# A change to a kernel

A Trainium2 kernel in raw Bass. Each change is traced through the code before it is run; then its result is given, and at the end why.

## The inputs

From the reference program:

~~~python
kernel_name = 'mk_conv_preact_d4_conv_nhwc16_r4_50ad56'
~~~

The reference program's inputs, by name, type and shape:

~~~text
x: float32 [4, 128, 128, 16]
L0_conv_h0: float32 [16, 16, 1, 1]
L0_conv_numerators: float32 [4, 16, 16, 8, 8]
L0_conv_denumerator: float32 [16, 16, 8, 8]
L1_conv_Wq: float32 [8, 8, 16, 4096]
L1_conv_bq: float32 [4096]
L1_conv_Wk: float32 [8, 8, 16, 4096]
L1_conv_bk: float32 [4096]
L1_conv_Wv: float32 [8, 8, 16, 4096]
L1_conv_bv: float32 [4096]
L1_conv_ln_scale: float32 [16]
L1_conv_ln_bias: float32 [16]
L1_conv_Wout: float32 [8, 8, 64, 1024]
L1_conv_bout: float32 [1024]
L2_conv_filters: float32 [3, 3, 16, 16]
L2_conv_bias: float32 [16]
L3_conv_h0: float32 [16, 16, 1, 1]
L3_conv_numerators: float32 [4, 16, 16, 8, 8]
L3_conv_denumerator: float32 [16, 16, 8, 8]
~~~

## The kernel

This version passes the check below. Parts that the changes do not touch are left out, as marked.

~~~python
from contextlib import ExitStack
import numpy as np
import concourse.bass as bass
from concourse import mybir
ALU = mybir.AluOpType
ACT = mybir.ActivationFunctionType
AX = mybir.AxisListType
F32 = mybir.dt.float32
def allocators(nc, ctx, prefix):
    sems = []
    def clear():
        nc.clear_and_free_semaphores(sems)
        nc.all_engine_barrier()
    ctx.callback(clear)
    def sb(name, shape, dt=F32):
        return ctx.enter_context(nc.sbuf_tensor(prefix + name, shape, dt))
    def ps(name, shape):
        return ctx.enter_context(nc.psum_tensor(prefix + name, shape, F32))
    def sem(name):
        sems.append(nc.alloc_semaphore(name=prefix + name))
        return sems[-1]
    return sb, ps, sem
L, FW, B, C = 128, 64, 4, 16
# ... lines 24 to 98 left out
GROUPS = L // 4
# ... lines 100 to 111 left out
def build_filters(nc, io, image, spare, tables, stage, lags, stored, scratch, const):
# ... lines 113 to 118 left out
    KB, PIECES = L // 8, 8
    with ExitStack() as ctx:
        sb, ps, sem = allocators(nc, ctx, "f_")
# ... lines 122 to 127 left out
        ident_0, average, fwd_w, stats, groups = tables
# ... lines 129 to 136 left out
        raw = early[:, 0:512].rearrange("p (t n) -> p t n", t=8)
# ... lines 138 to 150 left out
        tables_in, stats_ready = sem("tables_in"), sem("stats_ready")
# ... lines 152 to 171 left out
        def _(sp):
# ... lines 173 to 189 left out
            def store(pair, jp, piece):
# ... lines 191 to 193 left out
            def step(pair, jp):
# ... lines 195 to 257 left out
        def _(pe):
# ... lines 259 to 280 left out
            def step(q, k, chunks, chunks_before):
# ... lines 282 to 305 left out
        def _(act):
# ... lines 307 to 337 left out
            def step(pair, jp, chunks):
# ... lines 339 to 366 left out
        def _(dve):
# ... lines 368 to 409 left out
            def step(q):
# ... lines 411 to 468 left out
KB, RING, NEAR = L // 2 // LAGS, 4, 11
EVEN, ODD, SUM = range(3)
EARLY = 2
def filter_tensor(nc, name):
    return nc.sbuf_tensor(name, [128, RING, 3, C, 2, 4 * KB], F32)
# ... lines 474 to 477 left out
def tables_tensors(sb):
    return sb("ident", [128, 128]), sb("average", [128, 128]), sb("fwd_w", [L, 2, 128]), sb("stats", [128, 32, 6]), sb("groups", [128, 8])
# ... lines 480 to 496 left out
def filtered_layer(nc, io, layer, image, tables, staged, patches, spare, filt, scratch, const, out_dram, tag):
# ... lines 498 to 517 left out
    with ExitStack() as ctx:
        sb, ps, sem = allocators(nc, ctx, tag)
        ident, average, fwd_w, stats, groups = tables
        inv_w = sb("inv_w", [128, 2, L])
        eps = sb("eps", [128, 1])
        warm = sb("warm", [128, 1])
        dev = sb("dev", [128, 32, 2])
        spread = sb("spread", [128, 32, 2])
        mean = sb("mean", [128, 32])
        var = sb("var", [128, 32])
        std = sb("std", [128, 32])
        rstd = sb("rstd", [128, 32])
        with nc.sbuf_tensor(tag + "xt", [128, 8, PATCHES], F32) as xt:
# ... lines 531 to 543 left out
        tot = direct[1][:].rearrange("p b f -> p (b f)")[:, 0:64]
        img = [a[:].rearrange("p (j g) t -> p j (g t)", j=4) for a in (*acc[0], *acc[1])] + [a[:] for a in direct]
        zeroed = sem("zeroed")
        sum_ready, mean_ready, dev_ready, sq_ready = sem("sum_ready"), sem("mean_ready"), sem("dev_ready"), sem("sq_ready")
# ... lines 548 to 599 left out
        def _(sp):
            if staged is not None:
                stage, stored = staged
# ... lines 603 to 634 left out
            def load_products(m):
                par, pair, c = m // C, m % C // 2, m % 2
                n = FW if par == 0 else 4 * (LAST_BATCH - GROUPS // 2)
                sp.dma_start(prod[FW * c:FW * c + n, par, 2 * pair:2 * pair + 2],
                             scratch["products"][FW * par:FW * par + n, 2 * pair:2 * pair + 2, c]).then_inc(odd_in if par else even_in, 16)
# ... lines 640 to 647 left out
            for c in range(2):
                at = slice(4 * (LAST_BATCH - GROUPS // 2), FW - 4)
                sp.dma_start(prod[FW * c + at.start:FW * c + at.stop, 1], scratch["products"][FW + at.start:FW + at.stop, :, c]).then_inc(late_in, 16)
# ... lines 651 to 654 left out
            if patches is not None:
                sp.dma_start(spare[:, 0], slabs(io["Wq"])[0]).then_inc(slab_in[0], 16)
                sp.wait_ge(last_in, 16 * 8)
                sp.dma_start(spare[:, 1], slabs(io["Wk"])[0]).then_inc(slab_in[1], 16)
                for b in range(B):
                    sp.wait_ge(moved, 4 * b + 4)
                    sp.dma_start(scratch["patches"][b // 2][:, :, 256 * (b % 2):256 * (b % 2) + 256],
                                 xt[:, :, 256 * b:256 * b + 256]).then_inc(patches_stored[b], 16)
# ... lines 663 to 665 left out
        def _(pe):
# ... lines 667 to 672 left out
            nc.tensor.matmul(tot.rearrange("p (n s) -> p n s", s=2), average[:],
                             stats[:].rearrange("p n (s k) -> p n s k", k=3)[:, :, :, 1], start=True, stop=True).then_inc(sum_ready, 1)
# ... lines 675 to 678 left out
            nc.tensor.matmul(tot, average[:], spread[:].rearrange("p n s -> p (n s)"), start=True, stop=True).then_inc(sum_ready, 1)
# ... lines 680 to 710 left out
            def group(n, k):
# ... lines 712 to 718 left out
                if g == 1:
                    pe.wait_ge(rows_ready, 2 * C)
# ... lines 721 to 745 left out
            def total_spreads(half):
                pe.wait_ge(paired, half + 1)
                nc.tensor.matmul(norm_tot, average[:], spread[:, 0:16].rearrange("p n s -> p (n s)"), start=True, stop=True).then_inc(sums_done, 1)
# ... lines 749 to 756 left out
            pe.wait_ge(even_in, 16 * C)
# ... lines 758 to 763 left out
            pe.wait_ge(odd_in, 16 * C)
# ... lines 765 to 768 left out
            for u in range(AHEAD, len(UNITS)):
                pe.wait_ge(added, u - AHEAD + 1 if patches is None else u - 4)
# ... lines 771 to 785 left out
        def _(pool):
            def sum_of_filters(n, k):
                pool.wait_ge(filt_in[k], filters_in(n, k))
                sum_filters(nc.gpsimd, filt, k).then_inc(filt_summed, 1)
            for k in range(EARLY):
                sum_of_filters(0, k)
            pool.wait_ge(freq_ready, 2 * C)
# ... lines 793 to 799 left out
            if patches is not None:
                for k in range(2):
                    pool.wait_ge(w_high, k + 1)
                    split_low(nc.gpsimd, w[k][:, 1], heads_of(spare[:, k], 0), w[k][:, 0]).then_inc(w_low, 1)
        @block.vector
        def _(dve):
            dve.memset(eps[:], 1e-5)
            dve.memset(rows[:, :, :, :, 0:LAGS].rearrange("p k b q t -> p (k b q) t"), 0.0).then_inc(zeroed, 1)
            nc.vector.memset(odd[:, :, :, 0:1], 0.0).then_inc(edge_set, 1)
            sample = stats[:].rearrange("p n (s k) -> p n s k", k=3)
            dve.wait_ge(sum_ready, 1)
            nc.vector.tensor_reduce(mean[:], tot.rearrange("p (n s) -> p n s", s=2), AX.X, ALU.add).then_inc(mean_ready, 1)
# ... lines 812 to 815 left out
            nc.vector.tensor_tensor(dev[:], dev[:], dev[:], ALU.mult).then_inc(sq_ready, 1)
# ... lines 817 to 819 left out
            dve.wait_ge(sum_ready, 2)
            nc.vector.tensor_reduce(var[:], tot.rearrange("p (n s) -> p n s", s=2), AX.X, ALU.add).then_inc(var_ready, 1)
            dve.wait_ge(std_ready, 1)
            nc.vector.reciprocal(rstd[:], std[:]).then_inc(rstd_ready, 1)
# ... lines 824 to 858 left out
            def centre_groups(half):
                dve.wait_ge(sums_done, 2 * half + 1)
                nc.vector.tensor_reduce(mean[:, 0:16], norm_tot.rearrange("p (n s) -> p n s", s=2), AX.X, ALU.add).then_inc(means_done, 1)
                dve.wait_ge(means_done, half + 1)
                nc.vector.tensor_tensor(dev[:, 0:16], sample_of[half][:, :, :, 1], mean[:, 0:16].unsqueeze(2).broadcast_to([128, 16, 2]),
                                        ALU.subtract).then_inc(centred, 1)
                dve.wait_ge(centred, half + 1)
                nc.vector.tensor_tensor(dev[:, 0:16], dev[:, 0:16], dev[:, 0:16], ALU.mult).then_inc(squared, 1)
                dve.wait_ge(squared, half + 1)
                nc.vector.scalar_tensor_tensor(out=spread[:, 0:16], in0=sample_of[half][:, :, :, 2], scalar=1.0 / 128, in1=dev[:, 0:16],
                                               op0=ALU.mult, op1=ALU.add).then_inc(paired, 1)
                pick_groups(norm_mean[:, 2 * half:2 * half + 2], mean[:, 0:16], 2 * half)
# ... lines 871 to 875 left out
            def select_groups(half):
                dve.wait_ge(sums_done, 2 * half + 2)
                nc.vector.tensor_reduce(var[:, 0:16], norm_tot.rearrange("p (n s) -> p n s", s=2), AX.X, ALU.add).then_inc(vars_done, 1)
                dve.wait_ge(roots_done, half + 1)
                nc.vector.reciprocal(rstd[:, 0:16], std[:, 0:16]).then_inc(inverted, 1)
                dve.wait_ge(inverted, half + 1)
                pick_groups(norm_rstd[:, 2 * half:2 * half + 2], rstd[:, 0:16], 2 * half + 1).then_inc(moments_ready, 1)
                dve.wait_ge(moments_ready, half + 1)
            for u, (quarter, b) in enumerate(UNITS):
                dve.wait_ge(done, u + 1)
                at = image[:, b, :, 4 * quarter:4 * quarter + 4]
                nc.vector.tensor_tensor(at, at, img[place(u)].rearrange("p j w -> p w j"), ALU.add).then_inc(added, 1)
                if patches is not None:
                    dve.wait_ge(added, u + 1)
                    for g in range(2 * quarter, 2 * quarter + 2):
                        op = nc.vector.bn_stats(stats[:, 8 * b + g], image[:, b, :, 2 * g:2 * g + 2])
# ... lines 892 to 896 left out
            if patches is not None:
                centre_groups(1)
                for b in range(2):
                    at = slice(256 * b, 256 * b + 256)
                    dve.wait_ge(patches_stored[b], 16)
                    nc.vector.tensor_scalar(xt[:, :, at], xt[:, :, at], norm_mean[:, b:b + 1], norm_rstd[:, b:b + 1],
                                            ALU.subtract, ALU.mult).then_inc(scaled, 1)
                select_groups(1)
                for b in range(2):
                    at = slice(256 * b, 256 * b + 256)
                    dve.wait_ge(x_high, b + 1)
                    split_low(nc.vector, x[:, 1, :, at], xt[:, :, at], x[:, 0, :, at]).then_inc(x_low, 1)
        @block.scalar
        def _(act):
            if staged is not None:
                stage, stored = staged
                for at in range(4, 8):
                    store_filters(act, scratch, stage, stored, LAST_PAIR, 1, at)
            act.wait_ge(zeroed, 1)
            nc.scalar.activation(warm[:], eps[:], ACT.Sqrt)
            act.wait_ge(var_ready, 1)
            nc.scalar.activation(std[:], var[:], ACT.Sqrt, bias=eps[:, 0:1]).then_inc(std_ready, 1)
            for v in range(2 * C):
# ... lines 920 to 923 left out
                if staged is not None and FETCH_AT <= v < FETCH_AT + 4 * EARLY:
                    if v == FETCH_AT:
                        for jp in range(2):
                            act.wait_ge(stored[jp], 16 * 8 * (LAST_PAIR + 1))
                    k, q = divmod(v - FETCH_AT, 4)
                    load_filters(act, filt, scratch, layer, k, k, q).then_inc(filt_in[k], 16)
# ... lines 930 to 932 left out
                if v in TURN_AT:
# ... lines 934 to 937 left out
                    lower_columns(nc.scalar, filt, 0, phases, column, True).then_inc(first_turned, 1)
            def lower_half(g):
                n, k = divmod(g, RING)
                act.wait_ge(filt_in[k], filters_in(n, k))
                for phases in (slice(EVEN, SUM), slice(SUM, 3)):
                    if phases.start == SUM:
                        act.wait_ge(filt_summed, g + 1)
                    lower_columns(nc.scalar, filt, k, phases, 0, False)
                    lower_columns(nc.scalar, filt, k, phases, 1, False).then_inc(turned, 1)
# ... lines 947 to 949 left out
            def store(n, k):
                act.wait_ge(acc_out, RING * n + k + 1)
                act.dma_start(scratch["products"][4 * (RING * n + k):4 * (RING * n + k) + 4].rearrange("s j c n -> (s j c) n"),
                              out[:, k].rearrange("p b t q -> p (b t q)")).then_inc(prod_stored[k], 16)
            lower_half(1)
            for g in range(GROUPS):
# ... lines 956 to 958 left out
                if g < GROUPS - 1:
                    store(*divmod(g, RING))
# ... lines 961 to 963 left out
            def move_tile(t):
                act.wait_ge(tiles, t + 1)
                nc.scalar.activation(xt[:, :, 64 * t:64 * t + 64], turn_tile[t].rearrange("p k (h r) -> p r (k h)", r=8),
                                     ACT.Copy).then_inc(moved, 1)
            def split_slab(k):
                act.wait_ge(slab_in[k], 16)
                split_high(nc.scalar, w[k][:, 0], heads_of(spare[:, k], 0)).then_inc(w_high, 1)
            def take_root(half):
                act.wait_ge(vars_done, half + 1)
                nc.scalar.activation(std[:, 0:16], var[:, 0:16], ACT.Sqrt, bias=eps[:, 0:1]).then_inc(roots_done, 1)
            if patches is not None:
# ... lines 975 to 983 left out
                for b in range(2):
                    at = slice(256 * b, 256 * b + 256)
                    act.wait_ge(scaled, b + 1)
                    split_high(nc.scalar, x[:, 0, :, at], xt[:, :, at]).then_inc(x_high, 1)
                take_root(1)
            if out_dram is not None:
                for b in range(B):
                    act.wait_ge(added, QUARTERS * (b + 1))
                    act.dma_start(out_dram[b], image[:, b]).then_inc(out_stored, 16)
                act.wait_ge(out_stored, 16 * B)
PATCHES = 1024
# ... lines 995 to 1006 stand in the diff
    USED_AT = {v: n for n, v in enumerate(USE_ORDER)}
    Q, K = 0, 1
    with ExitStack() as ctx:
        sb, ps, sem = allocators(nc, ctx, tag)
        with nc.sbuf_tensor(tag + "sums", [128, 4, N], F32) as sums:
            pass
        u_out = sb("u_out", [128, 2, 2, N], R32)
        bias = [sb(f"bias_{n}", [128, 8, 4]) for n in "qkv"]
        scale_shift = sb("scale_shift", [128, 8, 2])
        bout = sb("bout", [128, 8])
        eps = sb("eps", [128, 1])
# ... lines 1018 to 1020 left out
        with nc.sbuf_tensor(tag + "spill", [128, SPILLED, N], F32) as spill:
            pass
        w_out = [sb(f"w_out{k}", [128, 2, 8, 8, C], R32) for k in range(2)]
        qf = sb("qf", [128, 2, 2, N])
        pf = sb("pf", [128, 2, 2, N])
        bank = [ps(f"bank{k}", [128, N]) for k in range(8)]
# ... lines 1027 to 1030 left out
        rest_of_x = store[:, 0]
        xs = raw[:, 1]
        acc_q, acc_k, freq, bank_back = bank[0:2], bank[2], (bank[3:5], bank[5:7]), bank[7]
        moments = bank[3:7]
        transforms_in, consts_in, vec_in, bias_in, bout_in, over_dims_in = (sem(n) for n in (
            "transforms_in", "consts_in", "vec_in", "bias_in", "bout_in", "over_dims_in"))
# ... lines 1037 to 1040 left out
            "qf_done", "qf_out", "kf_done", "pf_ready", "o_done", "o_out"))
        added_up, mean_done, centred, squared, paired, squares_added, var_done, std_ready, inverted = (sem(n) for n in (
            "added_up", "mean_done", "centred", "squared", "paired", "squares_added", "var_done", "std_ready", "inverted"))
        v_done, spilled, normed_ready, affine_ready, used = (sem(n) for n in ("v_done", "spilled", "normed_ready", "affine_ready", "used"))
        out_in = [sem(f"out_in{k}") for k in range(2)]
# ... lines 1046 to 1051 stand in the diff
            w_dram = io["Wout"].rearrange("a b (h d e) n -> h d e (a b) n", h=4, e=2)
            def load_query_or_key(b, half, d):
                if half == 0 and d == 1:
                    sp.wait_ge(low[b], 1)
                elif d:
                    sp.wait_ge(low[b], SPLITS * half + 2 * d - 1)
                sp.dma_start(raw[:, b], slabs(io[("Wq", "Wk")[b]])[d]).then_inc(raw_in[b], 16)
            def load_value(half, d):
# ... lines 1060 to 1064 left out
                sp.dma_start(raw[:, d % 2], slabs(io["Wv"])[d]).then_inc(raw_in[d % 2], 16)
# ... lines 1066 to 1072 left out
            for n, name in enumerate(("patch_q", "patch_k")):
                sp.dma_start(to_freq[n][:].rearrange("p d f -> p (d f)"), const[name]).then_inc(transforms_in, 16)
            for n, name in enumerate(("bq", "bk", "bv")):
                for e in range(2):
                    sp.dma_start(bias[n][64 * e:64 * e + 64], io[name].rearrange("(d a p h) -> a p d h", d=8, a=2, h=4)[e]
                                 ).then_inc(bias_in, 16)
            sp.dma_start(gather[:], const["patch_back"]).then_inc(consts_in, 16)
            sp.dma_start(over_dims[:], const["over_dims"]).then_inc(over_dims_in, 16)
            with nc.allow_non_contiguous_dma(reason="16 values and the bias, once"):
                for e in range(2):
                    for k, name in enumerate(("ln_scale", "ln_bias")):
                        sp.dma_start(scale_shift[64 * e:64 * e + 64, :, k],
                                     io[name].rearrange("(o d a) -> a o d", o=1, a=2)[e].broadcast_to([64, 8])).then_inc(vec_in, 16)
                for s in range(8):
                    sp.dma_start(bout[C * s:C * s + C], io["bout"].rearrange("(c r s) -> s c r", r=8, s=8)[s]).then_inc(bout_in, 16)
            for half in range(2):
# ... lines 1089 to 1095 left out
                if half == 0:
# ... lines 1097 to 1101 left out
                    sp.dma_start(xs, scratch["patches"][1]).then_inc(xs_in, 16)
                for j in range(2, 32):
                    load_out(half, j)
                    if half == 0 and j == 16:
                        sp.wait_ge(x_low, 2)
                        load_query_or_key(K, 1, 0)
# ... lines 1108 to 1117 stand in the diff
                half, t = divmod(T, STEPS)
                if T == STEPS and (n == Q or k == 0):
                    pe.wait_ge(summed, 3 if n == K else k + 1)
                    pe.wait_ge(x_low, 2)
                elif n == Q and T:
# ... lines 1123 to 1132 left out
            def transform(T, n, k):
                pe.wait_ge(out[n], 2 * T + k + 1)
                if T == STEPS and k == 0:
                    pe.wait_ge(summed, 7 if n else 5)
# ... lines 1137 to 1142 left out
            def back(T, k):
                pe.wait_ge(pf_ready, 2 * T + k + 1)
                if T == STEPS and k == 0:
                    pe.wait_ge(summed, 8)
# ... lines 1147 to 1151 left out
            def step(T):
# ... lines 1153 to 1170 left out
            def average(half, head):
# ... lines 1172 to 1177 left out
            def value(half, v):
# ... lines 1179 to 1192 left out
                mm.then_inc(v_done, 1)
            def output(half, j):
                k = j % 2
                pe.wait_ge(out_low, 32 * half + j + 1)
                for r in (range(8) if j < 31 else LAST_ROWS):
# ... lines 1198 to 1210 left out
            for half in range(2):
                T = STEPS * half + STEPS - 1
                for t in range(STEPS):
                    step(STEPS * half + t)
                average(half, 0)
                average(half, 1)
# ... lines 1217 to 1222 left out
                average(half, 2)
                average(half, 3)
# ... lines 1225 to 1240 left out
        def _(act):
            def split(b, half, t):
# ... lines 1243 to 1246 left out
                else:
                    act.wait_ge(v_done, 32 * half)
                split_high(nc.scalar, w[b][:, 0], heads_of(raw[:, b], t % 2)).then_inc(high[b], 1)
            def split_value(half, s):
# ... lines 1251 to 1254 left out
                else:
                    act.wait_ge(v_done, 32 * half + 2 * s - 2)
                split_high(nc.scalar, w[g][:, 0], heads_of(raw[:, d % 2], g)).then_inc(high[g], 1)
            def evacuate(T, n, k):
# ... lines 1259 to 1265 left out
                nc.scalar.activation(src[n][:, k], acc[:], ACT.Identity, bias=bias[n][:, d, at:at + 1]).then_inc(out[n], 1)
# ... lines 1267 to 1273 left out
            def take_square(half, head, i):
# ... lines 1275 to 1280 left out
                nc.scalar.activation(square[:, n % 2], store[:, head, 2 * i:2 * i + 2], ACT.Square).then_inc(squared, 1)
            def root(half, head):
# ... lines 1283 to 1286 left out
                nc.scalar.activation(inverse[:, head], moments[head][:], ACT.Sqrt, bias=eps[:, 0:1]).then_inc(std_ready, 1)
            def spill_out(half, v):
                d, head = v // 4, v % 4
                act.wait_ge(v_done, 32 * half + v + 1)
                if v >= 4:
                    act.wait_ge(kf_done if v >= 6 else qf_done, 2 * STEPS * (half + 1))
                nc.scalar.activation(spill[:, v], bank[v % RING][:], ACT.Identity, bias=bias[2][:, d, head:head + 1]).then_inc(spilled, 1)
            def shift(half, n):
                v = USE_ORDER[n]
                at = store[:, v % 4, v // 4]
# ... lines 1297 to 1299 left out
                nc.scalar.activation(at, at, ACT.Identity, scale=scale_shift[:, v // 4, 0:1], bias=scale_shift[:, v // 4, 1:2]
                                     ).then_inc(affine_ready, 1)
            def split_out(half, j):
# ... lines 1303 to 1309 left out
                split_high(nc.scalar, u_out[:, j % 2, 0], store[:, j % 4, j // 4]).then_inc(out_high, 1)
            act.wait_ge(bias_in, 96)
            for half in range(2):
# ... lines 1313 to 1371 left out
                for j in range(2, 32):
                    split_out(half, j)
                    if half == 0 and j == 10:
                        act.wait_ge(v_done, 32)
# ... lines 1376 to 1381 left out
        def _(dve):
            def split(b, half, t):
                dve.wait_ge(high[b], SPLITS * half + t)
                split_low(nc.vector, w[b][:, 1], heads_of(raw[:, b], t % 2), w[b][:, 0]).then_inc(low[b], 1)
            def split_value(half, s):
                d, g = s // 2, s % 2
                dve.wait_ge(high[g], SPLITS * half + STEPS + d)
                split_low(nc.vector, w[g][:, 1], heads_of(raw[:, d % 2], g), w[g][:, 0]).then_inc(low[g], 1)
            def product(T, k):
                dve.wait_ge(kf_done, 2 * T + k + 1)
                dve.wait_ge(qf_out, 2 * T + k + 1)
                for d in range(2):
                    op = nc.vector.tensor_tensor(pf[:, k, d], freq[K][d][:], qf[:, k, d], ALU.mult)
                op.then_inc(pf_ready, 1)
            def pixels_out(T, k):
# ... lines 1397 to 1402 stand in the diff
                for i in range(4):
                    at = store[:, head, 2 * i:2 * i + 2]
                    nc.vector.tensor_tensor(at, at, moments[head][:].unsqueeze(1).broadcast_to([128, 2, N]),
                                            ALU.subtract).then_inc(centred, 1)
            def add_squares(half, head, first):
# ... lines 1408 to 1427 left out
            def use(half, n):
                v = USE_ORDER[n]
                d, head = v // 4, v % 4
                at = store[:, head, d]
# ... lines 1432 to 1435 left out
                else:
                    dve.wait_ge(v_done, 32 * half + v + 1)
                    nc.vector.scalar_tensor_tensor(out=at, in0=bank[v % RING][:], scalar=bias[2][:, d, head:head + 1], in1=at,
                                                   op0=ALU.add, op1=ALU.mult).then_inc(used, 1)
            def split_out(half, j):
                dve.wait_ge(out_high, 32 * half + j + 1)
                split_low(nc.vector, w_out[j % 2][:, 1], raw_out[j % 2].rearrange("p (c r s) -> p r s c", r=8, s=8), w_out[j % 2][:, 0])
                split_low(nc.vector, u_out[:, j % 2, 1], store[:, j % 4, j // 4], u_out[:, j % 2, 0]).then_inc(out_low, 1)
            dve.memset(eps[:], 1e-6).then_inc(eps_set, 1)
            for half in range(2):
# ... lines 1446 to 1488 left out
                for j in range(2, 32):
                    split_out(half, j)
                    if half == 0 and j == 8:
                        dve.wait_ge(xs_in, 16)
                        for b in range(2):
                            at = slice(256 * b, 256 * b + 256)
                            nc.vector.tensor_scalar(xs[:, :, at], xs[:, :, at], mean[:, 2 + b:3 + b], rstd[:, 2 + b:3 + b],
# ... lines 1496 to 1502 left out
                        split(j // 26, 1, 0)
                if half == 0:
                    dve.wait_ge(bout_in, 16 * 8)
                dve.wait_ge(rest_in, 16 * (half + 1))
                for n, r in enumerate(LAST_ROWS):
# ... lines 1508 to 1515 stand in the diff
                if d == 0:
                    return
                n = 28 * half + 2 * (t - 2) + k
                pool.wait_ge(o_out, 2 * T + k + 1)
                if d == 1:
                    if half:
                        pool.wait_ge(acc_done, 8)
                    nc.gpsimd.tensor_tensor(sums[:, head], store[:, head, 0], store[:, head, 1], ALU.add).then_inc(added_up, 1)
                else:
                    pool.wait_ge(added_up, n - 3)
                    nc.gpsimd.tensor_tensor(sums[:, head], sums[:, head], store[:, head, d], ALU.add).then_inc(added_up, 1)
            def split_value(half, s):
                d, g = s // 2, s % 2
                pool.wait_ge(high[g], SPLITS * half + STEPS + d)
                split_low(nc.gpsimd, w[g][:, 1], heads_of(raw[:, d % 2], g), w[g][:, 0]).then_inc(low[g], 1)
            def normalise(half, n):
                v = USE_ORDER[n]
                at = store[:, v % 4, v // 4]
                pool.wait_ge(inverted, 4 * half + v % 4 + 1)
                nc.gpsimd.tensor_tensor(at, at, inverse[:, v % 4], ALU.mult).then_inc(normed_ready, 1)
            for half in range(2):
# ... lines 1537 to 1542 left out
                for k in range(2):
                    add(STEPS * half + STEPS - 1, k)
                for s in range(2, 6):
                    split_value(half, s)
                    if s == 4:
# ... lines 1548 to 1583 stand in the diff
                for dy in range(3):
                    for side in range(2):
                        rows = padded[16 * 7:128] if side == 0 else padded[0:16]
                        sp.dma_start(edge[32 * dy + 16 * side:32 * dy + 16 * side + 16, b],
                                     rows[:, b, 2 * side:2 * side + 16, dy:dy + L]).then_inc(edge_in[b], 16)
            sp.dma_start(average_2[:], const["average"]).then_inc(tables_in, 16)
            sp.dma_start(fwd_w[:], const["fwd_w"]).then_inc(tables_in, 16)
# ... lines 1591 to 1616 stand in the diff
                b, w4 = t // 4, t % 4
                act.wait_ge(turned, t + 1)
                nc.scalar.activation(image[:, b, 32 * w4:32 * w4 + 32, :].rearrange("h w c -> h (w c)"),
# ... lines 1620 to 1632 stand in the diff
                if t >= 3:
                    pe.wait_ge(moved, t - 2)
                for k in range(4):
                    mm = nc.tensor.transpose(turn[t % 3][:, k], res[:, t % 3, k], ident[:])
                mm.then_inc(turned, 1)
            for t in range(16):
# ... lines 1639 to 1642 left out
                for dy in range(3):
                    nc.tensor.matmul(acc[t % 3][:], band[:, dy], padded[:, b, 4 * w4 + 1:4 * w4 + 5, dy:dy + L],
                                     start=dy == 0, stop=False)
                if w4 == 0:
                    pe.wait_ge(edge_in[b], 16 * 6)
                nc.tensor.matmul(acc[t % 3][:], cross[:], edge[:, b, 4 * w4:4 * w4 + 4], start=False, stop=True).then_inc(acc_done, 1)
                if t >= 1:
                    turn_tile(t - 1)
            turn_tile(15)
# ... lines 1652 to 1661 stand in the diff
            nc.vector.tensor_tensor(dev[:], sample[:, :, :, 1], mean[:].unsqueeze(2).broadcast_to([128, B, 16]),
                                    ALU.subtract).then_inc(step, 1)
            dve.wait_ge(step, 3)
            nc.vector.tensor_tensor(dev[:], dev[:], dev[:], ALU.mult).then_inc(step, 1)
            dve.wait_ge(step, 4)
            nc.vector.scalar_tensor_tensor(out=spread[:], in0=sample[:, :, :, 2], scalar=1.0 / 128, in1=dev[:],
                                           op0=ALU.mult, op1=ALU.add).then_inc(step, 1)
            dve.wait_ge(sum_ready, 2)
            nc.vector.tensor_reduce(var[:], tot[:], AX.X, ALU.add).then_inc(step, 1)
            dve.wait_ge(std_ready, 1)
            nc.vector.reciprocal(rstd[:], std[:]).then_inc(step, 1)
# ... lines 1673 to 1681 stand in the diff
            for t in range(16):
                dve.wait_ge(acc_done, t + 1)
                if t >= 3:
# ... lines 1685 to 1691 stand in the diff
            take_stats(B - 1)
            dve.wait_ge(image_ready, B)
def build(nc, io, const, out):
    scratch = {
        "filters": nc.dram_tensor("filters_dram", (GROUPS, 128, 8, 2, 256), F32, kind="Internal").ap(),
        "spectrum": nc.dram_tensor("spectrum_dram", (2, C, L, B * ROW), F32, kind="Internal").ap(),
        "products": nc.dram_tensor("products_dram", (L, C, 2, B * L), F32, kind="Internal").ap(),
        "patches": nc.dram_tensor("patches_dram", (2, 128, 8, N), F32, kind="Internal").ap(),
    }
    with nc.sbuf_tensor("mean1", [128, B], F32) as mean, nc.sbuf_tensor("rstd1", [128, B], F32) as rstd:
# ... lines 1702 to 1708 stand in the diff
            with nc.sbuf_tensor("stage", [128, 2, GROUPS, 4, L // 8, 4], F32) as stage:
# ... lines 1710 to 1715 stand in the diff
            w = [sb(f"w{k}", [128, 2, 8, 2, 128], R32) for k in range(2)]
            with ExitStack() as inner:
                sb, ps, sem = allocators(nc, inner, "a_")
                tables = tables_tensors(sb)
# ... lines 1720 to 1734 stand in the diff
    "L1_conv_ln_scale": "ln_scale", "L1_conv_ln_bias": "ln_bias", "L1_conv_Wout": "Wout", "L1_conv_bout": "bout",
    "L2_conv_filters": "filters3", "L2_conv_bias": "bias3",
    "L3_conv_h0": "h01", "L3_conv_numerators": "num1", "L3_conv_denumerator": "den1",
}
def kernel(**inputs):
# ... lines 1740 to 1744 left out
    arrays, io, const = {}, {}, {}
    for name, short in INPUTS.items():
        a = _np.ascontiguousarray(inputs[name])
        arrays[f"in_{name}"] = a
        io[short] = nc.dram_tensor(f"in_{name}", a.shape, _mybir.dt.from_np(a.dtype), kind="ExternalInput").ap()
    for layer in range(2):
        io[f"num{layer}"] = io[f"num{layer}"][0]
    for name, table in {**dft_tables(), **patch_tables()}.items():
        a = _np.ascontiguousarray(table.astype(_np.float32))
        arrays[f"const_{name}"] = a
        const[name] = nc.dram_tensor(f"const_{name}", a.shape, _mybir.dt.float32, kind="ExternalInput").ap()
    out = nc.dram_tensor("out_dram", (4, 128, 128, 16), _mybir.dt.float32, kind="ExternalOutput").ap()
    build(nc, io, const, out)
    r = _run(nc, [arrays], core_ids=[0])
    return r.results[0]["out_dram"]
~~~

## The check

Each version is built for the chip and then run in the instruction-level simulator with its race detector on. The run must end, and the outputs must be finite and agree with the reference within bounds. A version can fail by a data race, a semaphore race, a deadlock, NaN or inf, wrong values, a read of memory that it has not written, or a refusal by the build. The simulator fills memory that was never written with NaN and refuses most reads of bytes that still belong to an earlier tile.

## Change 1, to the kernel above

~~~diff
--- before.py
+++ after.py
@@ -995,12 +995,9 @@
 N = 512
 def slabs(w):
     return w.rearrange("r s c (d n) -> d (s c) r n", d=8)
-def moments_tensors(sb, ps):
-    return (sb("average", [128, 128]), sb("eps", [128, 1]), sb("stats", [128, B, 8, 6]), sb("dev", [128, B, 16]),
-            sb("spread", [128, B, 16]), sb("var", [128, B]), sb("std", [128, B]), ps("tot", [128, B, 16]))
 def heads_of(slab, g):
     return slab.rearrange("p r (e h) -> p r h e", h=4)[:, :, 2 * g:2 * g + 2, :]
-def patch_mixer(nc, io, x, w, store, mean, rstd, raw, scratch, const, tag):
+def patch_mixer(nc, io, x, w, store, mean, rstd, raw, after, first_half, scratch, const, tag):
     STEPS, SPLITS, SLABS, SPILLED, RING = 16, 24, 12, 8, 3
     BANK_OF_ROW, LAST_ROWS = (3, 4, 5, 6, 7, 2, 0, 1), (6, 7, 5, 0, 1, 2, 3, 4)
     USE_ORDER = [8, 9, 10, 11] + [v for n in range(8) for v in (n, 12 + n)] + list(range(20, 32))
@@ -1046,6 +1043,8 @@
         out_high, out_low, tile_done, acc_done, summed, stored, rest_in = (sem(n) for n in (
             "out_high", "out_low", "tile_done", "acc_done", "summed", "stored", "rest_in"))
         xs_in, scaled, x_high, x_low = sem("xs_in"), sem("scaled"), sem("x_high"), sem("x_low")
+        band, cross, bias_3, average_3, patch_stats = after
+        zeroed, after_in, stats_done = sem("zeroed"), sem("after_in"), sem("stats_done")
         block = ctx.enter_context(nc.Block())
         @block.sync
         def _(sp):
@@ -1108,10 +1107,28 @@
                     if j == 31:
                         sp.wait_ge(out_low, 32 * half + 29)
                         sp.dma_start(rest_of_x, scratch["patches"][half]).then_inc(rest_in, 16)
-                for n, r in enumerate(LAST_ROWS):
-                    sp.wait_ge(summed, 8 * half + n + 1)
-                    sp.dma_start(scratch["patches"][half][:, r], rest_of_x[:, r]).then_inc(stored, 16)
-            sp.wait_ge(stored, 16 * 16)
+                if half == 0:
+                    for n, r in enumerate(LAST_ROWS):
+                        sp.wait_ge(summed, n + 1)
+                        sp.dma_start(scratch["patches"][0][:, r], rest_of_x[:, r]).then_inc(stored, 16)
+                else:
+                    sp.wait_ge(stored, 16 * 8)
+                    sp.wait_ge(v_done, 64)
+                    sp.dma_start(first_half[:], scratch["patches"][0]).then_inc(after_in, 16)
+                    sp.wait_ge(zeroed, 1)
+                    for s in range(8):
+                        for dx in range(3):
+                            at = s + dx - 1
+                            if 0 <= at < 8:
+                                sp.dma_start(band[C * at:C * at + C, :, C * s:C * s + C],
+                                             io["filters3"][:, dx].rearrange("y i j -> i y j")).then_inc(after_in, 16)
+                    for dy in range(3):
+                        sp.dma_start(cross[32 * dy:32 * dy + 16, 0:C], io["filters3"][dy, 0]).then_inc(after_in, 16)
+                        sp.dma_start(cross[32 * dy + 16:32 * dy + 32, 7 * C:8 * C], io["filters3"][dy, 2]).then_inc(after_in, 16)
+                    for s in range(8):
+                        sp.dma_start(bias_3[C * s:C * s + C, :], io["bias3"].rearrange("(c o) -> c o", o=1)).then_inc(after_in, 16)
+                    sp.dma_start(average_3[:], const["average_groups"]).then_inc(after_in, 16)
+            sp.wait_ge(after_in, 16 * 38)
         @block.tensor
         def _(pe):
             def project(T, n, k):
@@ -1397,6 +1414,7 @@
                 dve.wait_ge(o_done, 2 * T + k + 1)
                 if T == STEPS and k == 0:
                     dve.wait_ge(stored, 16 * 8)
+                    dve.wait_ge(stats_done, 1)
                 nc.vector.tensor_copy(store[:, 2 * (T % 2) + k, T % STEPS // 2], bank_back[:]).then_inc(o_out, 1)
             def centre(half, head):
                 dve.wait_ge(mean_done, 4 * half + head + 1)
@@ -1508,8 +1526,16 @@
                     dve.wait_ge(acc_done, 8 * half + n + 1)
                     nc.vector.scalar_tensor_tensor(out=rest_of_x[:, r], in0=bank[BANK_OF_ROW[r]][:], scalar=bout[:, r:r + 1],
                                                    in1=rest_of_x[:, r], op0=ALU.add, op1=ALU.add).then_inc(summed, 1)
+                dve.wait_ge(summed, 8 * half + 8)
+                for b in range(2):
+                    for r in range(8):
+                        op = nc.vector.bn_stats(patch_stats[:, 2 * half + b, r], rest_of_x[:, r, 256 * b:256 * b + 256])
+                op.then_inc(stats_done, 1)
+            dve.wait_ge(stats_done, 2)
         @block.gpsimd
         def _(pool):
+            pool.memset(band[:], 0.0)
+            pool.memset(cross[:], 0.0).then_inc(zeroed, 1)
             def add(T, k):
                 half, t = divmod(T, STEPS)
                 d, head = t // 2, 2 * (t % 2) + k
@@ -1548,36 +1574,27 @@
                         normalise(half, 0)
                 for n in range(1, 32):
                     normalise(half, n)
-def local_conv(nc, io, image, tables, scratch, const, tag):
+def local_conv(nc, io, image, tables, after, halves, padded, edge, scratch, const, tag):
     with ExitStack() as ctx:
         sb, ps, sem = allocators(nc, ctx, tag)
-        xt = sb("xt", [128, 8, PATCHES])
-        padded = sb("padded", [128, B, 18, L + 2])
-        average, eps, stats, dev, spread, var, std, tot = moments_tensors(sb, ps)
+        band, cross, bias, average, stats = after
+        eps, dev, spread, var, std, tot = (sb("eps", [128, 1]), sb("dev", [128, B, 16]), sb("spread", [128, B, 16]),
+                                           sb("var", [128, B]), sb("std", [128, B]), ps("tot", [128, B, 16]))
         mean, rstd = sb("mean", [128, B]), sb("rstd", [128, B])
         ident, average_2, fwd_w, stats_2, groups = tables
-        band = sb("band", [128, 3, 128])
-        cross = sb("cross", [96, 128])
-        bias = sb("bias", [128, 1])
-        edge = sb("edge", [96, B, 16, L])
         res = sb("res", [128, 3, 4, L])
         acc = [ps(f"acc{k}", [128, 4, L]) for k in range(3)]
         turn = [ps(f"turn{k}", [128, 4, 128]) for k in range(3)]
-        zeroed, w_in, ident_in, bias_in = sem("zeroed"), sem("w_in"), sem("ident_in"), sem("bias_in")
+        ident_in = sem("ident_in")
         edge_in = [sem(f"edge_in{b}") for b in range(B)]
         acc_done, res_ready, turned, moved = sem("acc_done"), sem("res_ready"), sem("turned"), sem("moved")
-        xt_in = [sem(f"xt_in{b}") for b in range(B)]
-        average_in, stats_ready, step, sum_ready = sem("average_in"), sem("stats_ready"), sem("step"), sem("sum_ready")
+        step, sum_ready = sem("step"), sem("sum_ready")
         std_ready, normed, border = sem("std_ready"), sem("normed"), sem("border")
         tables_in, image_ready = sem("tables_in"), sem("image_ready")
         sample = stats[:].rearrange("p b r (s k) -> p b (r s) k", k=3)
         block = ctx.enter_context(nc.Block())
         @block.sync
         def _(sp):
-            for b in range(B):
-                sp.dma_start(xt[:, :, 256 * b:256 * b + 256], scratch["patches"][b // 2][:, :, 256 * (b % 2):256 * (b % 2) + 256]
-                             ).then_inc(xt_in[b], 16)
-            sp.dma_start(average[:], const["average_groups"]).then_inc(average_in, 16)
             sp.wait_ge(border, 2)
             for b in range(B):
                 sp.wait_ge(normed, b + 1)
@@ -1591,26 +1608,12 @@
             sp.wait_ge(tables_in, 32)
         @block.gpsimd
         def _(pool):
-            pool.memset(band[:], 0.0)
-            pool.memset(cross[:], 0.0).then_inc(zeroed, 1)
             pool.memset(padded[:, :, 0:18:17, :], 0.0).then_inc(border, 1)
             pool.wait_ge(border, 1)
             pool.memset(padded[:, :, :, 0:L + 2:L + 1], 0.0).then_inc(border, 1)
         @block.scalar
         def _(act):
-            act.wait_ge(zeroed, 1)
-            for s in range(8):
-                for dx in range(3):
-                    at = s + dx - 1
-                    if 0 <= at < 8:
-                        act.dma_start(band[C * at:C * at + C, :, C * s:C * s + C],
-                                      io["filters3"][:, dx].rearrange("y i j -> i y j")).then_inc(w_in, 16)
-            for dy in range(3):
-                act.dma_start(cross[32 * dy:32 * dy + 16, 0:C], io["filters3"][dy, 0]).then_inc(w_in, 16)
-                act.dma_start(cross[32 * dy + 16:32 * dy + 32, 7 * C:8 * C], io["filters3"][dy, 2]).then_inc(w_in, 16)
             act.dma_start(ident[:], const["ident"]).then_inc(ident_in, 16)
-            for s in range(8):
-                act.dma_start(bias[C * s:C * s + C, :], io["bias3"].rearrange("(c o) -> c o", o=1)).then_inc(bias_in, 16)
             act.wait_ge(step, 6)
             nc.scalar.activation(std[:], var[:], ACT.Sqrt, bias=eps[:, 0:1]).then_inc(std_ready, 1)
             for t in range(16):
@@ -1620,13 +1623,10 @@
                                      turn[t % 3][:].rearrange("h a n -> h (a n)"), ACT.Copy).then_inc(moved, 1)
         @block.tensor
         def _(pe):
-            pe.wait_ge(average_in, 16)
-            pe.wait_ge(stats_ready, 8 * B)
             nc.tensor.matmul(tot[:], average[:], sample[:, :, :, 1], start=True, stop=True).then_inc(sum_ready, 1)
             pe.wait_ge(step, 5)
             nc.tensor.matmul(tot[:], average[:], spread[:], start=True, stop=True).then_inc(sum_ready, 1)
             pe.wait_ge(border, 2)
-            pe.wait_ge(w_in, 16 * 28)
             pe.wait_ge(ident_in, 16)
             def turn_tile(t):
                 pe.wait_ge(res_ready, t + 1)
@@ -1652,10 +1652,6 @@
         @block.vector
         def _(dve):
             dve.memset(eps[:], 1e-5).then_inc(step, 1)
-            for b in range(B):
-                dve.wait_ge(xt_in[b], 16)
-                for r in range(8):
-                    nc.vector.bn_stats(stats[:, b, r], xt[:, r, 256 * b:256 * b + 256]).then_inc(stats_ready, 1)
             dve.wait_ge(sum_ready, 1)
             nc.vector.tensor_reduce(mean[:], tot[:], AX.X, ALU.add).then_inc(step, 1)
             dve.wait_ge(step, 2)
@@ -1673,9 +1669,8 @@
             dve.wait_ge(step, 7)
             for b in range(B):
                 nc.vector.tensor_scalar(padded[:, b, 1:17, 1:L + 1].rearrange("p w (h r) -> p r w h", r=8),
-                                        xt[:, :, 256 * b:256 * b + 256].rearrange("p r (w h) -> p r w h", h=16),
+                                        halves[b // 2][:, :, 256 * (b % 2):256 * (b % 2) + 256].rearrange("p r (w h) -> p r w h", h=16),
                                         mean[:, b:b + 1], rstd[:, b:b + 1], ALU.subtract, ALU.mult).then_inc(normed, 1)
-            dve.wait_ge(bias_in, 16 * 8)
             def take_stats(b):
                 dve.wait_ge(moved, 4 * b + 4)
                 image_stats(nc, image, stats_2, b).then_inc(image_ready, 1)
@@ -1685,7 +1680,7 @@
                     dve.wait_ge(turned, t - 2)
                 nc.vector.scalar_tensor_tensor(
                     out=res[:, t % 3].rearrange("p w (h r) -> p (w h) r", r=8), in0=acc[t % 3][:].rearrange("p w (h r) -> p (w h) r", r=8),
-                    scalar=bias[:, 0:1], in1=xt[:, :, 64 * t:64 * t + 64].rearrange("p r n -> p n r"),
+                    scalar=bias[:, 0:1], in1=halves[t // 8][:, :, 64 * (t % 8):64 * (t % 8) + 64].rearrange("p r n -> p n r"),
                     op0=ALU.add, op1=ALU.add).then_inc(res_ready, 1)
                 if t % 4 == 2 and t > 4:
                     take_stats(t // 4 - 1)
@@ -1702,7 +1697,15 @@
         with ExitStack() as ctx:
             sb, ps, sem = allocators(nc, ctx, "p_")
             patches_stored = [sem(f"patches_stored{b}") for b in range(B)]
+            with filter_tensor(nc, "filt1") as filt1:
+                with nc.sbuf_tensor("spare", [128, 2, 8, 512], F32) as spare:
+                    with nc.sbuf_tensor("image1", [128, B, L, C], F32) as image1:
+                        pass
+            with nc.sbuf_tensor("edge", [96, B, 16, L], F32) as edge:
+                pass
             raw = sb("raw_weights", [128, 2, 8, 512])
+            with nc.sbuf_tensor("first_half", [128, 8, N], F32) as first_half:
+                pass
             with nc.sbuf_tensor("image0", [128, B, L, C], F32) as image:
                 pass
             x = sb("xn", [128, 2, 8, N], R32)
@@ -1710,6 +1713,9 @@
                 pass
             with filter_tensor(nc, "filt0") as filt:
                 pass
+            with nc.sbuf_tensor("rest_of_x", [128, 8, N], F32):
+                with nc.sbuf_tensor("padded", [128, B, 18, L + 2], F32) as padded:
+                    pass
             store = sb("store", [128, 4, 8, N])
             with nc.sbuf_tensor("lags", [128, 2, 2, L // LAGS, C, LAGS], R32) as lags:
                 pass
@@ -1720,15 +1726,14 @@
                 stored = [sem(f"stored{k}") for k in range(2)]
                 build_filters(nc, io, image, raw, tables, stage, lags, stored, scratch, const)
                 filtered_layer(nc, io, 0, image, tables, (stage, stored), (x, w, mean, rstd, patches_stored), raw, filt, scratch, const, None, "c0_")
-            patch_mixer(nc, io, x, w, store, mean, rstd, raw, scratch, const, "m_")
-    with ExitStack() as ctx:
-        sb, ps, sem = allocators(nc, ctx, "e_")
-        image = sb("image1", [128, B, L, C])
-        tables = tables_tensors(sb)
-        local_conv(nc, io, image, tables, scratch, const, "l_")
-        with filter_tensor(nc, "filt1") as filt:
-            with nc.sbuf_tensor("spare", [128, 2, 8, 512], F32) as spare:
-                filtered_layer(nc, io, 1, image, tables, None, None, spare, filt, scratch, const, out, "c3_")
+            with ExitStack() as inner:
+                sb, ps, sem = allocators(nc, inner, "n_")
+                after = (sb("band", [128, 3, 128]), sb("cross", [96, 128]), sb("bias", [128, 1]), sb("average_groups", [128, 128]),
+                         sb("patch_stats", [128, B, 8, 6]))
+                patch_mixer(nc, io, x, w, store, mean, rstd, raw, after, first_half, scratch, const, "m_")
+                tables = tables_tensors(sb)
+                local_conv(nc, io, image1, tables, after, (first_half, store[:, 0]), padded, edge, scratch, const, "l_")
+                filtered_layer(nc, io, 1, image1, tables, None, None, spare, filt1, scratch, const, out, "c3_")
 INPUTS = {
     "x": "x", "L0_conv_h0": "h00", "L0_conv_numerators": "num0", "L0_conv_denumerator": "den0",
     "L1_conv_Wq": "Wq", "L1_conv_bq": "bq", "L1_conv_Wk": "Wk", "L1_conv_bk": "bk", "L1_conv_Wv": "Wv", "L1_conv_bv": "bv",
~~~

### Trace

1. The hunks, in order.
- `moments_tensors` is deleted; `patch_mixer` gains `after`, `first_half`.
- New semaphores `zeroed`, `after_in`, `stats_done` in `patch_mixer`.
- SP: half 1 is no longer stored to DRAM; SP loads `first_half`, `band`, `cross`, `bias_3`, `average_3` on `after_in`; the final wait is `16 * 38`.
- `pixels_out`: new wait `stats_done >= 1`.
- DVE: 16 `bn_stats` per half, `rest_of_x` into `patch_stats`; Pool zeroes `band`, `cross`.
- `local_conv`: `xt`, its loads, weight loads, `bn_stats` and their waits go; it reads `halves`, takes `padded`, `edge`.
- `build`: `filt1`, `spare`, `image1`, `edge`, `first_half`, `padded` become freed aliases; layers 2 and 3 run inside the `p_` scope.

2. Count on `after_in`. `first_half` 1; `band` 8·3 − 2 = 22 (s=0,dx=0 gives −1; s=7,dx=2 gives 8); `cross` 6; bias 8; average 1: 38. The old `w_in` constant 28 = 22 + 6 agrees. The only wait is for the full 608, so shared increments cannot meet it early. Destinations are disjoint blocks.

3. `stored`. Only 8 stores remain, total 128. Both `sp.wait_ge(stored, 16 * 8)` and the DVE wait ask for the full value. The SP wait also orders the DRAM read of `patches[0]` after its writes. The half-1 reload reads `patches[1]`, which is written in layer 0 and now never overwritten.

4. Alias map, assuming the stack pattern the kernel is built on (a freed tensor shares its address with the next allocation). Let A be the base after `mean1`, `rstd1`; KiB per partition.
- `raw` 2·8·512·4 = 32: A..A+32. `edge` 4·16·128·4 = 32: the same range.
- `filt1`: [128,4,3,16,2,4·KB]; KB depends on `LAGS`, which is left out. With KB = 8 it is 48: A..A+48; `spare` A+48..80; `image1` A+80..112.
- `first_half` 16: A+32..48; `x` 32: A+32..64.
- `store` 64: A+64..128. `rest_of_x` placeholder A+64..80 equals `store[:, 0]`; `padded` 4·18·130·4 = 37,440 bytes from A+80, to about A+116.6.

5. Does `image1` overlap `padded`? With KB = 8 both start at A+80. The value of KB decides it. `filt0` aliases `store` (64 KiB) in layer 0; `filt` takes 384·4·KB·4 bytes = 6·KB KiB. KB = 64 // LAGS. `lags` [128,2,2,L//LAGS,C,LAGS] is 32 KiB whatever LAGS is. `stage` rows of 8·2·256 per group in `scratch["filters"]` are 4096 elements per partition per group; a ring slot of `filt` holds 3·16·2·4·KB = 384·KB elements, two of three phases loaded: 256·KB. For KB = 8 that is 2048, half of 4096. For KB = 4 it would be 1024, a quarter. KB = 8 is taken here; with it `image1` is A+80..112 and `padded` A+80..116.6.

6. Step 5 assumed that the name `image0` leaves no allocation between `x` and `store`. The printed lines: `image0` freed, `x` kept, `stage` freed, `filt0` freed, then the new pair, then `store`. All of lines 1702 to 1715 stand in the diff, so `store` starts at A+64 and the map holds. The order of nesting in the new lines is `filt1`, `spare`, `image1`, which with KB = 8 puts `image1` 48 + 32 above A. On that map the two overlap: `image1[:, b]` is bytes 8192·b..8192·(b+1) from A+80; `padded[:, b]` is bytes 9360·b..9360·(b+1).

7. With KB = 8, are the overlapping accesses ordered? ACT writes `image[:, b, 32*w4:32*w4+32, :]`, 2048 bytes at 2048·t, after `act.wait_ge(turned, t + 1)`. `turn_tile(t)` follows `res_ready >= t+1`, which follows `acc_done >= t+1`: matmul groups 0..t complete. PE group t' reads `padded[:, b', 4*w4+1:4*w4+5, dy:dy+L]`, rows of 520 bytes, from 9360·b' + 520·(4·w4+1).
- t=0 writes 0..2048; group 1 starts at 520·5 = 2600. Clear. Group 0 reads 520..2600 and is complete.
- t=1 writes 2048..4096; group 2 starts at 4680.
- t=3 writes 6144..8192; group 4 starts at 9360 + 520 = 9880.
- t=7 ends at 16384; group 8 starts at 19240.
- t=14 ends at 30720; group 15 starts at 28080 + 6760 = 34840.
With KB = 8 the write front trails the read front on every trip, and each overwritten row that the groups read was read by a group at or before t, counted by `acc_done`.

8. Other users of those `padded` bytes. The edge DMAs for batch b read `padded[:, b, 0:18]`; the PE waits `edge_in[b] >= 96` at w4 == 0, in group 4b. Tile t writes only bytes below 2048·(t+1). Batch b' begins at 9360·b'; the first tile reaching it: b'=1, t=4 (8192..10240), whose `acc_done` 5 follows `edge_in[1]`; b'=2 at 18720, t=9; b'=3 at 28080, t=13. Each follows the matching `edge_in`. The DVE writes (`normed`) precede SP's edge DMAs and the Pool memsets precede `sp.wait_ge(border, 2)`, so write-after-write is ordered too. On that map the overlap closes.

9. `first_half` over `x` (A+32..48). The load waits `v_done >= 64`, after the last value matmul of half 1; query and key projections precede it on PE, and the Trainium skill, "PSUM — Partial Sum Buffer", states that matmuls start and complete in program order. The writers of `x` in half 0 lead to `x_low`, which the PE waited on. `output` reads `u_out` and `w_out`; its matmul lines are left out.

10. In `local_conv`, `edge` (A..32), `first_half` (32..48), `store[:, 0]` (64..80) and `padded` are disjoint. In layer 3, `filt1`, `spare`, `image1` are disjoint from each other; the block's `clear()` barrier separates them from earlier users. `halves[1]` is read under the name `store`, as written; `first_half` under its own name.

11. `bn_stats`. `summed` counts 8 per half; `wait_ge(summed, 8*half+8)` gives 8 and 16, covering the same-engine read after write. SP's stores only read `rest_of_x` alongside. The next write, `tensor_copy` at T=16, k=0 into `store[:, 0, 0]`, waits `stats_done >= 1`, raised by the last `bn_stats` on the strict-FIFO DVE queue. Operands: 256 fp32 in, 6 out, all SBUF; indices 2·half+b run 0..3.

12. Removed waits in `local_conv` (`average_in`, `stats_ready`, `w_in`, `bias_in`, `xt_in`, `zeroed`). Their data now lands before `sp.wait_ge(after_in, 608)` and `dve.wait_ge(stats_done, 2)`, then the barrier. `zeroed` follows both Pool memsets. Index check: t=9 reads `halves[1]` columns 64..128, formerly 576..640 = 512+64. b=3 reads `halves[1]` 256..512.

13. Space. `after` adds 1536 + 512 + 512 + 768 bytes and the bias, about 3.4 KiB, to `patch_mixer`. Layer 3 now sits above 160 KiB (`raw`, `x`, `store`, `w` 32) like layer 0, whose tables and locals fitted there; it carries 3.4 KiB more. The totals cannot be formed: the local allocations are left out. `local_conv` adds 6 KiB `res` and tables.

14. Weighing. No fault follows from the printed lines. If KB is 8, the riskiest new access is ACT's write of `image1` over live `padded`, closed by `act.wait_ge(turned, t + 1)` through `res_ready`, `acc_done` and `edge_in[b]`. The remaining risks are SBUF space in layer 3 and the alias offsets. The forecast is a pass.

Verdict before the run: it passes the check (chance of passing: 66 in 100).

### Result

The version passed the check.

## Why change 1 passed

A near version read memory that it had not written, or went out of bounds:

~~~text
RuntimeError: Attempt to read data for sbuf tensor second_half (id: 18) accessed memory that's potentially conflicting with
  - p_store (line 16, 
~~~

From that version to this one:

~~~diff
--- before.py
+++ after.py
@@ -1714,5 +1714,5 @@
             with filter_tensor(nc, "filt0") as filt:
                 pass
-            with nc.sbuf_tensor("second_half", [128, 8, N], F32) as second_half:
+            with nc.sbuf_tensor("rest_of_x", [128, 8, N], F32):
                 with nc.sbuf_tensor("padded", [128, B, 18, L + 2], F32) as padded:
                     pass
@@ -1733,5 +1733,5 @@
                 patch_mixer(nc, io, x, w, store, mean, rstd, raw, after, first_half, scratch, const, "m_")
                 tables = tables_tensors(sb)
-                local_conv(nc, io, image1, tables, after, (first_half, second_half), padded, edge, scratch, const, "l_")
+                local_conv(nc, io, image1, tables, after, (first_half, store[:, 0]), padded, edge, scratch, const, "l_")
                 filtered_layer(nc, io, 1, image1, tables, None, None, spare, filt1, scratch, const, out, "c3_")
 INPUTS = {
~~~

The weak place is the second half of the patch mixer's output, which `local_conv` now reads from SBUF. Its bytes are written as `rest_of_x = store[:, 0]`, by the load on `rest_in` and by the `scalar_tensor_tensor` that raises `summed`. The line that keeps it right is `(first_half, store[:, 0])`: `halves[1]` is read under the tensor that wrote it.

The near version passed `second_half` there, a tensor freed at once and laid under `store`, 8·512·4 = 16 KiB, the size of `store[:, 0]`. No line writes under that name, so the bytes still belong to `p_store`, the tensor the message names. The rule comes from the message and the check: most reads of bytes that still belong to another tile are refused. The reader is likely the `tensor_scalar` on `halves[b // 2]` at b = 2; the printed part of the message names no instruction.

`first_half` is the same kind of alias, and is safe because `sp.dma_start(first_half[:], scratch["patches"][0])` writes it under its own name. The renamed `rest_of_x` tensor is never accessed; it only places `padded` 16 KiB above the start of `store`, clear of `store[:, 0]`. On a chip `second_half` would likely address the same bytes; not run.

The trace in hindsight. Step 10 decided it: `halves[1]` "is read under the name `store`, as written". Step 14 ranked the `image1` overlap above it.

Step 13 is false in "about 3.4 KiB": 1536 + 512 + 512 + 768 + 4 = 3332 bytes, about 3.3 KiB. Step 6 is false in saying that all those lines "stand in the diff": the `stage` allocation is printed in the kernel, not the diff; the map is unaffected.

Steps 4 to 8 rested on KB = 8, inferred because `LAGS` is left out; step 9 on left-out matmul lines; step 13 on left-out allocations. The run settles the space doubt; for the alias offsets it shows only that the simulator found no conflict, not that KB is 8.

To carry over. When a change drops a DRAM round trip and hands SBUF bytes to a later stage through freed, overlaid tensors, check for each read which tensor name last wrote those bytes, and that the read uses that name.
